# A change to a kernel

A Trainium2 kernel in raw Bass. Each change is traced through the code before it is run; then its result is given, and at the end why.

## The inputs

From the reference program:

~~~python
kernel_name = 'mk_xattn_ffn_d2_seqx_r4_b39f3d'
~~~

The reference program's inputs, by name, type and shape:

~~~text
x: float32 [4, 512, 512]
ctx_2048: float32 [4, 512, 512]
L0_ffn_Wr: float32 [512, 8]
L0_ffn_br: float32 [8]
L0_ffn_W1: float32 [512, 2048]
L0_ffn_b1: float32 [2048]
L0_ffn_W2: float32 [2048, 512]
L0_ffn_b2: float32 [512]
L0_ffn_A1: float32 [8, 16, 512]
L0_ffn_B1: float32 [8, 2048, 16]
L0_ffn_A2: float32 [8, 16, 2048]
L0_ffn_B2: float32 [8, 512, 16]
L1_xattn_Wq: float32 [512, 512]
L1_xattn_bq: float32 [512]
L1_xattn_Wkv: float32 [512, 1024]
L1_xattn_bkv: float32 [1024]
L1_xattn_Wp: float32 [512, 512]
L1_xattn_bp: float32 [512]
L1_ffn_w1: float32 [2048, 512]
L1_ffn_g1: float32 [512]
L1_ffn_w2: float32 [512, 2048]
L1_ffn_g2: float32 [2048]
~~~

## The kernel

This version passes the check below. Parts that the changes do not touch are left out, as marked.

~~~python
from contextlib import ExitStack
# ... lines 2 to 7 stand in the diff
ALU = mybir.AluOpType
ACT = mybir.ActivationFunctionType
AX = mybir.AxisListType.X
RMAX = bass.bass_isa.ReduceOp.max
RADD = bass.bass_isa.ReduceOp.add
P = 128
T = 2048
D = 512
F = 2048
NB = 4
KB = D // P
FB = F // P
TT = T // P
JT = D // P
E = 8
# ... lines 23 to 27 left out
LORA_SCALE = 2.0
# ... lines 29 to 37 left out
class Steps:
    def __init__(self, eng, sem, start=0, apart=None):
        self.eng, self.sem, self.start, self.n, self.apart = eng, sem, start, 0, apart
    def did(self, ins):
        ins.then_inc(self.sem, 1)
        self.n += 1
    def settle(self):
        self.eng.wait_ge(self.sem, self.start + self.n)
    def settle_apart(self):
        self.settle()
        self.eng.sem_inc(self.apart, 1)
    def then(self, ins):
        self.did(ins)
        self.settle()
def bcast(ap, n):
    return ap.unsqueeze(2).to_broadcast([ap.shape[0], ap.shape[1], n])
def blocks(ap, b):
    return ap.rearrange("p (a b) -> p a b", b=b)
def row(ap1, n):
# ... lines 57 to 69 stand in the diff
        def _(pool):
            pool.memset(c["ones"][:, :], 1.0).then_inc(sems["const"], 1)
            pool.memset(c["power"][:, :], -0.5).then_inc(sems["const"], 1)
            pool.wait_ge(sems["const"], 2)
            pool.affine_select(out=c["ident"][:, :], in_=c["ones"][:, :], compare_op=ALU.is_equal, fill=0.0,
                               base=0, pattern=[[-1, P]], channel_multiplier=1).then_inc(sems["const"], 1)
            pool.iota(c["expert"][:, :].rearrange("p (e r) -> p e r", e=E), [[1, E], [0, R]], base=0,
                      channel_multiplier=0, allow_small_or_imprecise_dtypes=True).then_inc(sems["const"], 1)
        @block.vector
        def _(dve):
            dve.wait_ge(sems["const"], 3)
            dve.tensor_copy(c["identb"][:, :], c["ident"][:, :])
def build_cross_quant(nc, c, a, x_in, ctxT, x1_d):
    with ExitStack() as ctx:
        m = Memory(nc, ctx)
        X = m.sb("a_x", [P, JT, D])
        CT = m.sb("a_ctxT", [P, KB, D])
        WV = m.sb("a_wsplit", [P, KB * D])
        Z = m.sb("a_z", [P, JT * D])
# ... lines 89 to 93 left out
        stats = m.sb("a_stats", [P, JT, 6])
        mv = m.sb("a_mv", [P, JT, 2])
        ve = m.sb("a_ve", [P, JT])
        rstd = m.sb("a_rstd", [P, JT])
# ... lines 98 to 105 left out
        ACC = m.ps("a_acc", [P, JT, D])
        x_in_s, ctx_in_s, out_s = m.sem("a_x_in"), m.sem("a_ctx_in"), m.sem("a_x1_out")
        ve_s, rstd_s, aw_s, awr_s = m.sem("a_ve_ready"), m.sem("a_rstd_ready"), m.sem("a_aw_ready"), m.sem("a_awr_ready")
        xq_s, wq_s, tp_s, xqt_s = m.sem("a_xq_ready"), m.sem("a_wq_ready"), m.sem("a_transposed"), m.sem("a_xqT_ready")
        acc_s, x1_s, v_s = m.sem("a_acc_ready"), m.sem("a_x1_ready"), m.sem("a_vector_steps")
        DVE_STEPS = 27
# ... lines 112 to 114 left out
        with nc.Block() as block:
            @block.sync
            def _(sp):
                with sp.Fori(0, NB) as n:
                    sp.wait_ge(x1_s, n + 1)
                    sp.wait_ge(out_s, n * 16 + 16)
                    sp.dma_start(X[:, :, :], x_in[bass.ds(n * D, D), :].rearrange("(j p) k -> p j k", p=P)).then_inc(x_in_s, 16)
                    sp.dma_start(CT[:, :, :], ctxT[:, bass.ds(n * D, D)].rearrange("(k p) n -> p k n", p=P)).then_inc(ctx_in_s, 16)
            @block.scalar
            def _(act):
                act.sem_inc(x1_s, 1)
                act.sem_inc(out_s, 16)
                with act.Fori(0, NB) as n:
                    act.dma_start(WM[:, 0, :], a["w1T"][bass.ds(n * P, P), :]).then_inc(wabs_in, 16)
                    act.dma_start(WM[:, 1, :].rearrange("p (f n) -> p f n", f=4), a["w2T"][bass.ds(n * 4 * P, 4 * P), :].rearrange("(f p) n -> p f n", p=P)).then_inc(wabs_in, 16)
# ... lines 130 to 140 left out
            def _(pool):
                with pool.Fori(0, NB) as n:
                    pool.wait_ge(aw_s, n + 1)
                    pool.sem_inc(c["apart_pool"], 1)
                    pool.partition_all_reduce(awr[:, :], aw[:, :], P, RMAX).then_inc(awr_s, 1)
                    pool.wait_ge(ve_s, n + 1)
                    pool.tensor_tensor(rstd[:, :], ve[:, :], c["power"][:, 0:JT], ALU.pow).then_inc(rstd_s, 1)
            @block.vector
            def _(dve):
                with dve.Fori(0, NB) as n:
                    st = Steps(dve, v_s, n * DVE_STEPS, c["apart_dve"])
                    dve.wait_ge(ctx_in_s, n * 16 + 16)
                    dve.tensor_reduce(aw[:, :], CTb, AX, ALU.max, apply_absolute_value=True).then_inc(aw_s, 1)
                    dve.wait_ge(x_in_s, n * 16 + 16)
# ... lines 155 to 160 left out
                    dve.tensor_scalar(ve[:, :], mv[:, :, 1], LN_EPS, None, ALU.add).then_inc(ve_s, 1)
# ... lines 162 to 171 left out
                    dve.wait_ge(rstd_s, n + 1)
# ... lines 173 to 186 left out
                    dve.wait_ge(acc_s, n + 1)
                    dve.tensor_tensor(X[:, :, :], X[:, :, :], ACC[:, :, :], ALU.add).then_inc(x1_s, 1)
                    assert st.n == DVE_STEPS, st.n
            @block.tensor
            def _(pe):
                with pe.Fori(0, NB) as n:
                    pe.wait_ge(xq_s, n + 1)
                    for k in range(KB):
                        for j in range(JT):
                            last = pe.transpose(TP[:, k, j * P:(j + 1) * P], Z[:, j * D + k * P:j * D + (k + 1) * P],
                                                c["ident"][:, :])
                        last.then_inc(tp_s, 1)
                    pe.wait_ge(wq_s, n + 1)
                    pe.wait_ge(xqt_s, n * KB + KB)
                    for j in range(JT):
                        for k in range(KB):
# ... lines 203 to 228 stand in the diff
        top = m.sb("b_top", [P, JT, 8])
        topi = m.sb("b_topi", [P, JT, 8], U32)
        topf = m.sb("b_topf", [P, JT, 8])
        s4 = m.sb("b_small", [P, 4, JT])
# ... lines 233 to 317 stand in the diff
                    dve.wait_ge(ex_s, n + 1)
                    st.then(dve.tensor_reduce(rsum, ex[:, :, :], AX, ALU.add))
                    st.then(dve.reciprocal(rsum, rsum))
                    st.did(dve.tensor_tensor(pr[:, :, :], ex[:, :, :], bcast(rsum, E), ALU.mult))
                    st.settle_apart()
                    for j in range(JT):
                        st.did(dve.max(top[:, j, :], pr[:, j, :]))
                    st.settle_apart()
                    for j in range(JT):
                        st.did(dve.max_index(topi[:, j, :], top[:, j, :], pr[:, j, :]))
                    st.settle()
                    st.did(dve.tensor_copy(topf[:, :, :], topi[:, :, :]))
                    st.did(dve.tensor_tensor(wsum, top[:, :, 0], top[:, :, 1], ALU.add))
                    st.then(dve.reciprocal(ratio, top[:, :, 0]))
                    st.then(dve.tensor_tensor(ratio, ratio, top[:, :, 1], ALU.mult))
                    for j in range(JT):
                        for k in range(2):
                            dve.tensor_scalar(MK[:, k, j, :], c["expert"][:, :], topf[:, j, k:k + 1], None,
                                              ALU.is_equal).then_inc(mk_s, 1)
# ... lines 337 to 368 stand in the diff
                        st.did(dve.scalar_tensor_tensor(X[:, j, :], ACC[:, j, :], top[:, j, 0:1], X[:, j, :],
# ... lines 370 to 426 stand in the diff
        WQ = m.sb("c_wq", [P, KB, D])
        WK = m.sb("c_wk", [P, KB, D])
        WVV = m.sb("c_wv", [P, KB, D])
        BQ = m.sb("c_bq", [P, D])
        BK = m.sb("c_bk", [P, D])
        BV = m.sb("c_bv", [P, KB])
        CTV = m.sb("c_ctx", [P, NB, KB, D])
# ... lines 434 to 438 left out
        X = m.sb("c_x", [P, 2, D])
        Z = m.sb("c_z", [P, D])
        ZT = m.sb("c_zT", [P, KB, P])
        CT = m.sb("c_ctx_tile", [P, 2, KB, P])
        stats = m.sb("c_stats", [P, 6])
        mv = m.sb("c_mv", [P, 2])
        ve = m.sb("c_ve", [P, 1])
        rstd = m.sb("c_rstd", [P, 1])
# ... lines 447 to 457 left out
        wv_in, w_in = m.sem("c_wv_in"), m.sem("c_w_in")
        cv_in = [m.sem("c_ctx_in_%d" % n) for n in range(NB)]
        x_in, ct_in, vo_s = ([m.sem("c_" + k + p) for p in ("_even", "_odd")] for k in ("x_in", "ctx_tile_in", "v_out"))
        pv_s, vt_s, vtb_s, vtr_s, vi_s = (m.sem("c_v_" + k) for k in ("product", "added", "steps", "transposed", "copied"))
        ve_s, rstd_s, z_s, zp_s, zt_s, pq_s = (m.sem("c_" + k) for k in ("ve_ready", "rstd_ready", "z_ready", "z_transposed", "zT_ready", "qk_product"))
        qf_s, qi_s, qtr_s, qit_s, sk_s, skp_s, out_s = (m.sem("c_" + k) for k in ("qk_added", "qk_steps", "qk_transposed", "qkT_ready", "sk_ready", "sk_transposed", "out"))
        v_s, v2_s = m.sem("c_vector_steps"), m.sem("c_vector_steps_v")
# ... lines 465 to 474 left out
        with nc.Block() as block:
            @block.sync
            def _(sp):
                def load_x(t, par):
                    sp.dma_start(X[:, par, :], x2_d[bass.ds(t * P, P), :]).then_inc(x_in[par], 16)
                def load_ctx(t, par):
                    sp.dma_start(CT[:, par, :, :], a["ctxT"][:, bass.ds(t * P, P)].rearrange("(k p) n -> p k n", p=P)).then_inc(ct_in[par], 16)
# ... lines 482 to 495 left out
                        sp.sem_inc(c["apart_sp"], 1)
                        load_x(i * 2 + par, par)
                        sp.wait_ge(pq_s, i * 2 + (par - 1))
                        sp.sem_inc(c["apart_sp"], 1)
# ... lines 500 to 504 left out
                    pool.tensor_tensor(rstd[:, :], ve[:, :], c["power"][:, 0:1], ALU.pow).then_inc(rstd_s, 1)
# ... lines 506 to 509 left out
                def body(i, par, half, norm, product, quant):
                    t = i + 2
                    if norm:
                        act.wait_ge(zp_s, t + 1)
                        if type(i) is not int or i > -2:
                            act.wait_ge(pq_s, t)
                        act.copy(ZT[:, :, :], blocks(PZ[:, :], P)).then_inc(zt_s, 1)
                    if quant:
                        if par == 0:
                            act.wait_ge(out_s, half * 48 + 48)
                        here = slice(par * P, (par + 1) * P)
                        for n, k in enumerate((1, 0)):
                            act.wait_ge(qtr_s, i * 2 + (n + 3))
                            act.copy(QIT[:, k, :, here], blocks(PTR[:, k, 0:256].bitcast(BF16), P)).then_inc(qit_s, 1)
                        act.wait_ge(skp_s, i + 2)
                        act.copy(SKT[:, here], PSK[:, :]).then_inc(qit_s, 1)
                        if par == 1:
                            act.wait_ge(qit_s, i * 3 + 6)
                            for to, of in ((s["qT"], QIT[:, 0, :, :]), (s["kT"], QIT[:, 1, :, :])):
                                act.dma_start(to[:, :, bass.ds(half * 2 * P, 2 * P)].rearrange("g p t -> p g t"), of).then_inc(out_s, 16)
                            act.dma_start(s["skT"][:, bass.ds(half * 2 * P, 2 * P)], SKT[:, :]).then_inc(out_s, 16)
# ... lines 531 to 555 left out
                    st = Steps(dve, v_s, at, c["apart_dve"])
# ... lines 557 to 559 left out
                        dve.sem_inc(c["apart_dve"], 1)
# ... lines 561 to 660 left out
def build_attention(nc, c, a, s):
# ... lines 662 to 667 left out
    with ExitStack() as ctx:
# ... lines 669 to 699 left out
        sc_s, mx_s, nb_s, exp_s = m.sem("d_scores_ready"), m.sem("d_scaled"), m.sem("d_bias_ready"), m.sem("d_exp_done")
        tr_s, eva_s, evd_s, av_s, o_s, v_s = (m.sem("d_" + k) for k in ("transposed", "copied_by_scalar", "copied_by_vector", "av_done", "o_ready", "vector_steps"))
        with nc.Block() as block:
            def steps(eng, body):
                for g in range(G):
                    for par in range(2):
                        body(g * TT + par, g * TT // 2, par, par, g)
                    with eng.Fori(1, TT // 2 - 1) as i:
                        for par in range(2):
                            body(i * 2 + (g * TT + par), i + g * TT // 2, i * 2 + par, par, g)
                    for par in range(2):
                        body(g * TT + TT - 2 + par, g * TT // 2 + TT // 2 - 1, TT - 2 + par, par, g)
# ... lines 712 to 717 left out
            def first(w):
# ... lines 719 to 729 left out
                    sp.sem_inc(c["apart_sp"], 1)
# ... lines 731 to 748 left out
                        sp.sem_inc(c["apart_sp"], 1)
# ... lines 750 to 809 left out
                def body(w, half, n, par, g):
                    for j in range(HG):
                        exp(w, n, par, g, j)
                        for u in ON_ACT:
                            if (u // 2 + 1) % HG == j and not (j == 0 and first(w)):
                                copy_out(w - 1 if j == 0 else w, u)
# ... lines 816 to 829 left out
                    dve.sem_inc(c["apart_dve"], 1)
# ... lines 831 to 869 left out
                def body(w, half, n, par, g):
                    st = Steps(dve, v_s, w * VS + FIRST)
                    n1, g1 = ahead(n, g, 1)
                    def between(u):
                        if u == 2 and not first(w):
                            output(w - 1, half - 1 + par, 1 - par, st)
                        if u == U:
                            inverse_sums(w, par, st)
                        for v in ON_DVE:
                            if u == v + 2 or (u == U and v + 2 > U):
                                copy_out(w, v)
                    if g1 is not None:
                        scale_tile(w + 1, n1, g1, st, between)
                        st.settle()
                        assert st.n == VS, st.n
                    else:
                        for u in range(U + 1):
                            between(u)
                        output(w, half, par, st)
# ... lines 889 to 935 left out
                def body(w, half, n, par, g):
                    for j in range(HG):
                        transposes(w, 2 * j)
                        transposes(w, 2 * j + 1)
                        k = 1 + (j + 1) // HG
                        _, gk = ahead(n, g, k)
                        for h in range(2):
                            if gk is not None:
                                scores(w + k, half + (par + k) // 2, (par + k) % 2, gk, (2 * j + 2) % U + h)
                            if j >= 1:
                                products(w, 2 * j - 2 + h, g, par)
                            elif not first(w):
                                products(w - 1, U - 2 + h, before(n, g)[1], 1 - par)
# ... lines 949 to 951 left out
def build_output_and_bitlinear(nc, c, a, s, x2_d, out):
    with ExitStack() as ctx:
# ... lines 954 to 959 left out
        X = m.sb("e_x", [P, TT, D])
# ... lines 961 to 963 left out
        stats = m.sb("e_stats", [P, 6])
        mv = m.sb("e_mv", [P, 2])
        ve = m.sb("e_ve", [P, 2])
# ... lines 967 to 983 left out
        PH = m.ps("e_ph", [P, F])
# ... lines 985 to 991 left out
        ve_s, rp_s, m1_s, al_s = (m.sem("e_" + k) for k in ("variance_ready", "power_ready", "largest_ready", "alpha_ready"))
        vh_s, rph_s, m2_s, al3_s = (m.sem("e_" + k) for k in ("hidden_square_ready", "hidden_power_ready", "hidden_largest_ready", "out_factor_ready"))
        xi_s, xp_s, xt_s, h_s, relu_s, sq_s, hg_s, rr_s = (m.sem("e_" + k) for k in (
            "x_steps_ready", "x_transposed", "xT_ready", "h_ready", "relu_ready", "h_squared", "hg_ready", "h_fourth_summed"))
        yi_s, yp_s, yt_s, py_s, y_s = (m.sem("e_" + k) for k in ("h_steps_ready", "h_transposed", "hT_ready", "py_ready", "y_ready"))
        v_s, p_s = m.sem("e_vector_steps"), m.sem("e_pool_steps")
# ... lines 998 to 1008 left out
        with nc.Block() as block:
            @block.sync
            def _(sp):
                sp.dma_start(BP[:, :], row(a["bp"], D)).then_inc(bp_in, 16)
                def load(t, par, half):
                    if type(t) is not int or t > 1:
                        sp.wait_ge(otp_s, t - 1)
                        sp.sem_inc(c["apart_sp"], 1)
                        sp.wait_ge(x_in[par], half * 16)
                        sp.sem_inc(c["apart_sp"], 1)
                    sp.dma_start(OA[:, par, :], s["o"][bass.ds(t * P, P), :]).then_inc(o_in[par], 16)
                    sp.dma_start(X[:, bass.ds(t, 1), :].rearrange("p o n -> p (o n)"), x2_d[bass.ds(t * P, P), :]).then_inc(x_in[par], 16)
                def store(t):
                    sp.wait_ge(y_s, t + 1)
                    sp.sem_inc(c["apart_sp"], 1)
# ... lines 1024 to 1051 left out
                        pool.tensor_tensor(rp[:, 1:2], ve[:, 1:2], c["power"][:, 0:1], ALU.pow).then_inc(rph_s, 1)
# ... lines 1053 to 1056 left out
                        pool.tensor_tensor(rp[:, 0:1], ve[:, 0:1], c["power"][:, 0:1], ALU.pow).then_inc(rp_s, 1)
# ... lines 1058 to 1108 left out
                    st = Steps(dve, v_s, at, c["apart_dve"])
# ... lines 1110 to 1115 left out
                            dve.sem_inc(c["apart_dve"], 1)
# ... lines 1117 to 1147 left out
                        dve.sem_inc(c["apart_dve"], 1)
# ... lines 1149 to 1173 left out
            def _(pe):
                def body(i, par, half, project, hidden, output):
# ... lines 1176 to 1191 left out
                    if hidden:
                        pe.wait_ge(xt_s, i + 1)
                        pe.wait_ge(relu_s, i * 2 + 2)
                        for q in range(F // 512):
# ... lines 1196 to 1198 left out
                            if q % 2 == 1:
                                last.then_inc(h_s, 1)
# ... lines 1201 to 1207 left out
                    if output:
                        if type(i) is not int or i > 1:
                            pe.wait_ge(y_s, i - 1)
                        for f in range(FB):
                            last = pe.matmul(PY[:, :], YIT[:, f, :], W2I[:, f, :], start=(f == 0), stop=(f == FB - 1))
# ... lines 1213 to 1221 left out
def build_program(nc, a, scratch, out, only=None):
    with ExitStack() as ctx:
        m = Memory(nc, ctx)
        c = {"ones": m.sb("ones", [P, P]), "ident": m.sb("ident", [P, P]), "identb": m.sb("identb", [P, P], BF16),
             "expert": m.sb("expert", [P, P]), "power": m.sb("power", [P, 16]),
# ... lines 1227 to 1233 stand in the diff
            build_cross_quant(nc, c, a, a["x"], a["ctxT"], scratch["x1"])
        if only is None or "B" in only:
            build_experts(nc, c, a, scratch["x1"], scratch["x2"])
        if only is None or "C" in only:
            build_projections(nc, c, a, scratch, scratch["x2"])
        c["wp"] = m.sb("wp_scaled", [P, KB, D])
        c["w1i"] = m.sb("w1_steps", [P, KB, F], BF16)
        c["w2i"] = m.sb("w2_steps", [P, FB, D], BF16)
        if only is None or "D" in only:
            build_attention(nc, c, a, scratch)
        if only is None or "E" in only:
# ... lines 1245 to 1277 left out
~~~

## The check

Each version is built for the chip and then run in the instruction-level simulator with its race detector on. The run must end, and the outputs must be finite and agree with the reference within bounds. A version can fail by a data race, a semaphore race, a deadlock, NaN or inf, wrong values, a read of memory that it has not written, or a refusal by the build. The simulator fills memory that was never written with NaN and refuses most reads of bytes that still belong to an earlier tile.

## Change 1, to the kernel above

~~~diff
--- before.py
+++ after.py
@@ -2,6 +2,7 @@
 import concourse.bass as bass
 from concourse import mybir
 F32 = mybir.dt.float32
+F32R = mybir.dt.float32r
 BF16 = mybir.dt.bfloat16
 U16 = mybir.dt.uint16
 U32 = mybir.dt.uint32
@@ -57,13 +58,18 @@
     return ap1.rearrange("(o n) -> o n", o=1).to_broadcast([P, n])
 class Memory:
     def __init__(self, nc, ctx):
-        self.nc, self.ctx = nc, ctx
+        self.nc, self.ctx, self.sems = nc, ctx, []
     def sb(self, name, shape, dt=F32):
         return self.ctx.enter_context(self.nc.sbuf_tensor(name, shape, dt))
     def ps(self, name, shape, dt=F32):
         return self.ctx.enter_context(self.nc.psum_tensor(name, shape, dt))
     def sem(self, name):
-        return self.ctx.enter_context(self.nc.semaphore(name))
+        self.sems.append(self.nc.alloc_semaphore(name))
+        return self.sems[-1]
+    def free_sems(self):
+        self.nc.clear_and_free_semaphores(self.sems)
+        with self.nc.Block():
+            pass
 def build_constants(nc, sems, c):
     with nc.Block() as block:
         @block.gpsimd
@@ -203,26 +209,33 @@
                             last = pe.matmul(ACC[:, j, :], XQT[:, k, j * P:(j + 1) * P], CT[:, k, :],
                                              start=(k == 0), stop=(k == KB - 1))
                     last.then_inc(acc_s, 1)
+        m.free_sems()
 def build_experts(nc, c, a, x1_d, x2_d):
     with ExitStack() as ctx:
         m = Memory(nc, ctx)
         W1 = m.sb("b_w1", [P, KB, F])
         W2 = m.sb("b_w2", [P, FB, D])
-        A1T = m.sb("b_a1T", [P, KB, P])
         B1 = m.sb("b_b1cat", [P, F])
         A2T = m.sb("b_a2T", [P, FB, P])
-        B2 = m.sb("b_b2cat", [P, D])
-        WR = m.sb("b_wr", [P, KB, E])
+        W1S = m.sb("b_w1_split", [P, 2, 2, KB, P])
+        B1S = m.sb("b_b1_split", [P, 2, 2, P])
+        W2S = m.sb("b_w2_split", [P, 2, 2, D])
+        A2S = m.sb("b_a2_split", [P, 2, 2, P])
+        A1S = m.sb("b_a1_split", [P, 2, KB, P])
+        B2S = m.sb("b_b2_split", [P, 2, D])
+        WRS = m.sb("b_wr_split", [P, 2, KB * E])
         BR = m.sb("b_br", [P, E])
         BIAS1 = m.sb("b_bias1", [P, FB])
         BIAS2 = m.sb("b_bias2", [P, D])
         X = m.sb("b_x", [P, JT, D])
         Z = m.sb("b_z", [P, JT, D])
-        ZT = m.sb("b_zT", [P, KB, D])
+        ZTS = m.sb("b_zT_split", [P, 2, KB, D])
         stats = m.sb("b_stats", [P, JT, 6])
         mv = m.sb("b_mv", [P, JT, 2])
         ve = m.sb("b_ve", [P, JT])
         rstd = m.sb("b_rstd", [P, JT])
+        t2p_s = m.sem("b_t2_product")
+        lgt_s, lgc_s = m.sem("b_logitsT"), m.sem("b_logitsT_copied")
         lg = m.sb("b_logits", [P, JT, E])
         ex = m.sb("b_exp", [P, JT, E])
         pr = m.sb("b_probs", [P, JT, E])
@@ -233,85 +246,161 @@
         mxl, rsum, ratio, wsum = s4[:, 0, :], s4[:, 1, :], s4[:, 2, :], s4[:, 3, :]
         MK = m.sb("b_mask", [P, 2, JT, P], BF16)
         MT = m.sb("b_maskT", [P, 2, D], BF16)
-        DG = m.sb("b_diag", [P, JT, P])
         RB = m.sb("b_ratio_bcast", [P, D])
-        T1 = m.sb("b_t1", [P, 2, D])
-        AG = m.sb("b_gelu", [P, 2, 2, D])
-        MIX = m.sb("b_mix", [P, 2, D])
-        T2 = m.sb("b_t2", [P, 2, D])
+        TS = m.sb("b_t_split", [P, 2, 2, D])
+        AGS = m.sb("b_gelu_split", [P, 2, 2, 2, D])
+        MIXS = m.sb("b_mix_split", [P, 2, 2, D])
+        WHOLE = m.sb("b_whole", [P, 2, D])
+        MIX = m.sb("b_mix", [P, D])
+        DG = blocks(MIX[:, :], P)
+        LGT = WHOLE[0:E, 0, :]
         ACC = m.ps("b_acc", [P, JT, D])
         PT2 = m.ps("b_pt2", [P, 2, D])
         PH = m.ps("b_ph", [P, 2, D])
-        w_in, x_in_s, out_s = m.sem("b_w_in"), m.sem("b_x_in"), m.sem("b_x2_out")
-        ve_s, rstd_s, z_s, zp_s, zt_s = (m.sem("b_" + k) for k in ("ve_ready", "rstd_ready", "z_ready", "z_transposed", "zT_ready"))
-        lg_s, sh_s, ex_s, mk_s, mkp_s, mt_s = (m.sem("b_" + k) for k in ("logits", "shifted", "exp_done", "mask_ready", "mask_transposed", "maskT_ready"))
-        rb_s, t1_s, t1m_s = m.sem("b_ratio_product"), m.sem("b_t1_product"), m.sem("b_t1_masked")
-        h_s, g_s, mix_s, down_s = m.sem("b_h_ready"), m.sem("b_gelu_ready"), m.sem("b_mix_ready"), m.sem("b_down_done")
-        t2m_s, acc_s, x2_s, v_s = m.sem("b_t2_masked"), m.sem("b_acc_ready"), m.sem("b_x2_ready"), m.sem("b_vector_steps")
-        DVE_STEPS = 57
-        WLOADS = 10
+        small_in, z_in, x_in_s, out_s = m.sem("b_small_in"), m.sem("b_z_in"), m.sem("b_x_in"), m.sem("b_x2_out")
+        w_in = [m.sem("b_w_in_%d" % q) for q in range(4)]
+        ve_s, rstd_s, z_s, zp_s, zh_s, zl_s = (m.sem("b_" + k) for k in ("ve_ready", "rstd_ready", "z_ready", "z_transposed", "zT_high", "zT_low"))
+        sh0_s, sl0_s = m.sem("b_small_high"), m.sem("b_small_low")
+        lg_s, sh_s, ex_s, mk_s, mkp_s = (m.sem("b_" + k) for k in ("logits", "shifted", "exp_done", "mask_ready", "mask_transposed"))
+        rb_s, t1_s, t1r_s, th_s, t1m_s = (m.sem("b_" + k) for k in ("ratio_product", "t1_product", "t1_masked", "t_high", "t1_split"))
+        w1h_s, b1h_s, w2h_s = (m.sem("b_" + k) for k in ("w1_high", "b1_high", "w2_high"))
+        w1s_s, b1s_s, w2s_s, w1_s = (m.sem("b_" + k) for k in ("w1_split_ready", "b1_split_ready", "w2_split_ready", "w1_used"))
+        h_s, g_s, gh_s, mx_s, mh_s, lo_s, down_s = (m.sem("b_" + k) for k in (
+            "h_ready", "gelu_ready", "gelu_high", "mix_ready", "mix_high", "low_ready", "down_done"))
+        t2r_s, t2m_s, acc_s, x2_s, v_s = (m.sem("b_" + k) for k in ("t2_masked", "t2_split", "acc_ready", "x2_ready", "vector_steps"))
+        LN_AT, POW_AT, Z_AT, BIAS_AT = 2, 4, 6, 10
+        SMALL = ((WRS[:, :, :], X[:, 2, 0:KB * E]), (B2S[:, :, :], X[:, 1, :]), (A1S[:, :, :, :].rearrange("p h k e -> p h (k e)"), X[:, 0, :]))
+        W1B = lambda f: W1[:, :, f * P:(f + 1) * P]
+        def minus(eng, out, x, y):
+            return eng.tensor_tensor(out.bitcast(F32R), x, y, ALU.subtract)
+        def steps(eng, body):
+            with eng.Fori(0, NB - 1) as n:
+                body(n, True)
+            body(NB - 1, False)
         with nc.Block() as block:
             @block.sync
             def _(sp):
-                def load(to, of):
-                    sp.dma_start(to, of).then_inc(w_in, 16)
-                sp.dma_start(X[:, :, :], x1_d[0:D, :].rearrange("(j p) k -> p j k", p=P)).then_inc(x_in_s, 16)
-                load(WR[:, :, :], a["Wr"].rearrange("(k p) e -> p k e", p=P))
-                load(BR[:, :], row(a["br"], E))
-                load(A1T[:, :, :], a["A1T"].rearrange("(k p) e -> p k e", p=P))
-                load(BIAS1[:, :], a["b1"])
-                load(W1[:, :, :], a["W1"].rearrange("(k p) f -> p k f", p=P))
-                load(B1[:, :], a["B1c"])
-                load(A2T[:, :, :], a["A2T"].rearrange("(f p) e -> p f e", p=P))
-                load(W2[:, :, :], a["W2"].rearrange("(f p) d -> p f d", p=P))
-                load(B2[:, :], a["B2c"])
-                load(BIAS2[:, :], row(a["b2"], D))
-                with sp.Fori(1, NB) as n:
-                    sp.wait_ge(out_s, n * 16)
-                    sp.dma_start(X[:, :, :], x1_d[bass.ds(n * D, D), :].rearrange("(j p) k -> p j k", p=P)).then_inc(x_in_s, 16)
+                rows = lambda n: x1_d[bass.ds(n * D, D), :].rearrange("(j p) k -> p j k", p=P)
+                sp.dma_start(Z[:, :, :], rows(0)).then_inc(z_in, 16)
+                for to, of in ((X[:, 2, 0:KB * E].rearrange("p (k e) -> p k e", e=E), a["Wr"].rearrange("(k p) e -> p k e", p=P)),
+                               (BR[:, :], row(a["br"], E)), (blocks(X[:, 0, :], P), a["A1T"].rearrange("(k p) e -> p k e", p=P)),
+                               (BIAS1[:, :], a["b1"]), (X[:, 1, :], a["B2c"]), (BIAS2[:, :], row(a["b2"], D))):
+                    sp.dma_start(to, of).then_inc(small_in, 16)
+                for q in range(4):
+                    cols, fs = slice(q * F // 4, (q + 1) * F // 4), slice(q * FB // 4, (q + 1) * FB // 4)
+                    for to, of in ((W1[:, :, cols], a["W1"][:, cols].rearrange("(k p) f -> p k f", p=P)), (B1[:, cols], a["B1c"][:, cols]),
+                                   (W2[:, fs, :], a["W2"][cols, :].rearrange("(f p) d -> p f d", p=P)),
+                                   (A2T[:, fs, :], a["A2T"][cols, :].rearrange("(f p) e -> p f e", p=P))):
+                        sp.dma_start(to, of).then_inc(w_in[q], 16)
+                sp.wait_ge(sl0_s, 3)
+                sp.dma_start(X[:, :, :], rows(0)).then_inc(x_in_s, 16)
+                def body(n, follows):
+                    if follows:
+                        sp.wait_ge(zp_s, n * KB + KB)
+                        sp.dma_start(Z[:, :, :], rows(n + 1)).then_inc(z_in, 16)
+                    sp.wait_ge(x2_s, n + 2)
+                    sp.sem_inc(c["apart_sp"], 1)
+                    sp.dma_start(x2_d[bass.ds(n * D, D), :].rearrange("(j p) k -> p j k", p=P), X[:, :, :]).then_inc(out_s, 16)
+                    sp.wait_ge(out_s, n * 16 + 16)
+                    if follows:
+                        sp.sem_inc(c["apart_sp"], 1)
+                        sp.dma_start(X[:, :, :], rows(n + 1)).then_inc(x_in_s, 16)
+                steps(sp, body)
             @block.gpsimd
             def _(pool):
-                with pool.Fori(0, NB) as n:
-                    pool.wait_ge(ve_s, n + 1)
-                    pool.tensor_tensor(rstd[:, :], ve[:, :], c["power"][:, 0:JT], ALU.pow).then_inc(rstd_s, 1)
+                def low(to, of):
+                    return minus(pool, to(1), of, to(0))
+                def low_w1(f, count):
+                    pool.wait_ge(w1h_s, count + 1)
+                    low(lambda h: W1S[:, f % 2, h, :, :], W1B(f % FB)).then_inc(w1s_s, 1)
+                def low_b1(f, count):
+                    pool.wait_ge(b1h_s, count + 1)
+                    low(lambda h: B1S[:, f % 2, h, :], B1[:, f % FB * P:(f % FB + 1) * P]).then_inc(b1s_s, 1)
+                power = lambda count: (pool.wait_ge(ve_s, count), pool.tensor_tensor(
+                    rstd[:, :], ve[:, :], c["power"][:, 0:JT], ALU.pow).then_inc(rstd_s, 1))
+                power(1)
+                for f in range(2):
+                    low_w1(f, f)
+                    low_b1(f, f)
+                def body(n, follows):
+                    for f in range(FB):
+                        u = n * FB + f
+                        if f + 2 < FB or follows:
+                            low_w1(f + 2, u + 2)
+                        pool.wait_ge(w2h_s, u * 2 + 2)
+                        low(lambda h: W2S[:, f % 2, h, :], W2[:, f, :]).then_inc(w2s_s, 1)
+                        low(lambda h: A2S[:, f % 2, h, :], A2T[:, f, :]).then_inc(w2s_s, 1)
+                        if f + 2 < FB or follows:
+                            low_b1(f + 2, u + 2)
+                        if f == POW_AT and follows:
+                            power(n + 2)
+                steps(pool, body)
             @block.scalar
             def _(act):
-                act.wait_ge(w_in, 16 * WLOADS)
-                with act.Fori(0, NB) as n:
+                act.sem_inc(down_s, 2)
+                act.sem_inc(x2_s, 1)
+                def high(to, of):
+                    return act.copy(to.bitcast(F32R), of)
+                def start(n):
                     for k in range(KB):
                         act.wait_ge(zp_s, n * KB + k + 1)
-                        act.copy(ZT[:, k, :], ACC[:, k, :]).then_inc(zt_s, 1)
+                        high(ZTS[:, 0, k, :], PH[:, k % 2, :]).then_inc(zh_s, 1)
+                start(0)
+                act.wait_ge(small_in, 16 * 6)
+                for t, whole in SMALL:
+                    high(t[:, 0, :], whole).then_inc(sh0_s, 1)
+                def body(n, follows):
+                    act.wait_ge(lgt_s, n + 1)
+                    act.copy(LGT, PT2[0:E, 0, :]).then_inc(lgc_s, 1)
                     act.wait_ge(sh_s, n + 1)
                     act.activation(ex[:, :, :], lg[:, :, :], ACT.Exp).then_inc(ex_s, 1)
+                    for k in range(2):
+                        act.wait_ge(t1r_s, n * 2 + k + 1)
+                        high(TS[:, 0, k, :], WHOLE[:, k, :]).then_inc(th_s, 1)
                     for f in range(FB):
+                        u = n * FB + f
                         for k in range(2):
-                            act.wait_ge(h_s, n * (2 * FB) + 2 * f + k + 1)
-                            if k == 0 and f >= 2:
-                                act.wait_ge(down_s, n * FB + f - 1)
-                            act.activation(AG[:, f % 2, k, :], PH[:, f % 2, :], ACT.Gelu_apprx_tanh,
+                            act.wait_ge(h_s, u * 2 + k + 1)
+                            if f >= 1:
+                                act.wait_ge(lo_s, u * 3 + (k - 2))
+                            act.activation(WHOLE[:, k, :], PH[:, f % 2, :], ACT.Gelu_apprx_tanh,
                                            bias=BIAS1[:, f:f + 1]).then_inc(g_s, 1)
-                    act.wait_ge(x2_s, n + 1)
-                    act.dma_start(x2_d[bass.ds(n * D, D), :].rearrange("(j p) k -> p j k", p=P), X[:, :, :]).then_inc(out_s, 16)
-                act.wait_ge(out_s, 16 * NB)
+                            act.wait_ge(g_s, u * 2 + k + 1)
+                            act.wait_ge(down_s, u + 1)
+                            high(AGS[:, f % 2, 0, k, :], WHOLE[:, k, :]).then_inc(gh_s, 1)
+                        act.wait_ge(mx_s, u + 1)
+                        high(MIXS[:, f % 2, 0, :], MIX[:, :]).then_inc(mh_s, 1)
+                    act.wait_ge(t2r_s, n + 1)
+                    high(TS[:, 0, 0, :], WHOLE[:, 0, :]).then_inc(th_s, 1)
+                    if follows:
+                        start(n + 1)
+                steps(act, body)
             @block.vector
             def _(dve):
-                dve.wait_ge(w_in, 16 * WLOADS)
-                with dve.Fori(0, NB) as n:
-                    st = Steps(dve, v_s, n * DVE_STEPS, c["apart_dve"])
-                    dve.wait_ge(x_in_s, n * 16 + 16)
+                def low(t, whole):
+                    return minus(dve, t[:, 1], whole, t[:, 0])
+                def mean_and_variance(n, st):
+                    dve.wait_ge(z_in, n * 16 + 16)
+                    dve.sem_inc(c["apart_dve"], 1)
                     for j in range(JT):
-                        st.did(dve.bn_stats(stats[:, j, :], X[:, j, :]))
+                        st.did(dve.bn_stats(stats[:, j, :], Z[:, j, :]))
                     st.settle_apart()
                     for j in range(JT):
                         st.did(dve.bn_aggr(mv[:, j, :], stats[:, j, :]))
                     st.settle()
                     dve.tensor_scalar(ve[:, :], mv[:, :, 1], LN_EPS, None, ALU.add).then_inc(ve_s, 1)
+                def normalise(n):
                     dve.wait_ge(rstd_s, n + 1)
                     for j in range(JT):
-                        dve.tensor_scalar(Z[:, j, :], X[:, j, :], mv[:, j, 0:1], rstd[:, j:j + 1],
+                        dve.tensor_scalar(Z[:, j, :], Z[:, j, :], mv[:, j, 0:1], rstd[:, j:j + 1],
                                           ALU.subtract, ALU.mult).then_inc(z_s, 1)
+                def start(n):
+                    for k in range(KB):
+                        dve.wait_ge(zh_s, n * KB + k + 1)
+                        minus(dve, ZTS[:, 1, k, :], PH[:, k % 2, :], ZTS[:, 0, k, :]).then_inc(zl_s, 1)
+                def router(n, st):
                     dve.wait_ge(lg_s, n + 1)
-                    st.then(dve.tensor_tensor(lg[:, :, :], blocks(PH[:, 0, 0:JT * E], E),
+                    st.then(dve.tensor_tensor(lg[:, :, :], blocks(PT2[:, 0, 0:JT * E], E),
                                               BR[:, :].unsqueeze(1).to_broadcast([P, JT, E]), ALU.add))
                     st.then(dve.tensor_reduce(mxl, lg[:, :, :], AX, ALU.max))
                     dve.tensor_tensor(lg[:, :, :], lg[:, :, :], bcast(mxl, E), ALU.subtract).then_inc(sh_s, 1)
@@ -337,32 +426,80 @@
                         dve.tensor_scalar(DG[:, j, :], c["ident"][:, :], ratio[:, j:j + 1], None,
                                           ALU.mult).then_inc(mk_s, 1)
                     dve.wait_ge(mkp_s, n + 1)
-                    st.did(dve.tensor_copy(MT[:, :, :], PT2[:, :, 0:D // 2].bitcast(BF16)))
+                    st.did(dve.tensor_copy(MT[:, :, :], ACC[:, 1:3, 0:D // 2].bitcast(BF16)))
                     dve.wait_ge(rb_s, n + 1)
                     st.did(dve.tensor_copy(RB[:, :], ACC[:, 0, :]))
                     dve.wait_ge(t1_s, n + 1)
                     st.settle()
+                    dve.scalar_tensor_tensor(WHOLE[:, 0, :], PT2[:, 1, :], LORA_SCALE, MT[:, 0, :], ALU.mult, ALU.mult).then_inc(t1r_s, 1)
+                    st.did(dve.scalar_tensor_tensor(WHOLE[:, 1, :], PT2[:, 1, :], LORA_SCALE, MT[:, 1, :], ALU.mult, ALU.mult))
+                    st.settle()
+                    dve.wait_ge(t1r_s, n * 2 + 1)
+                    dve.tensor_tensor(WHOLE[:, 1, :], WHOLE[:, 1, :], WHOLE[:, 0, :], ALU.subtract).then_inc(t1r_s, 1)
+                    dve.wait_ge(t1r_s, n * 2 + 2)
                     for k in range(2):
-                        st.did(dve.scalar_tensor_tensor(T1[:, k, :], PH[:, 1, :], LORA_SCALE, MT[:, k, :],
-                                                        ALU.mult, ALU.mult))
+                        dve.wait_ge(th_s, n * 3 + k + 1)
+                        low(TS[:, :, k, :], WHOLE[:, k, :]).then_inc(t1m_s, 1)
+                def high_w1(f):
+                    dve.tensor_copy(W1S[:, f % 2, 0, :, :].bitcast(F32R), W1B(f % FB)).then_inc(w1h_s, 1)
+                def high_b1(f):
+                    dve.tensor_copy(B1S[:, f % 2, 0, :].bitcast(F32R), B1[:, f % FB * P:(f % FB + 1) * P]).then_inc(b1h_s, 1)
+                first = Steps(dve, v_s, 0, c["apart_dve"])
+                mean_and_variance(0, first)
+                normalise(0)
+                start(0)
+                for n, (t, whole) in enumerate(SMALL):
+                    dve.wait_ge(sh0_s, n + 1)
+                    low(t, whole).then_inc(sl0_s, 1)
+                dve.wait_ge(w_in[0], 64)
+                for f in range(2):
+                    high_w1(f)
+                    high_b1(f)
+                PER_STEP = 55
+                def body(n, follows):
+                    st = Steps(dve, v_s, n * PER_STEP + first.n, c["apart_dve"])
+                    router(n, st)
+                    for f in range(FB):
+                        u = n * FB + f
+                        mix, gelu = MIXS[:, f % 2, :, :], AGS[:, f % 2, :, :, :]
+                        dve.wait_ge(w_in[(f + 2) % FB * 4 // FB], 64)
+                        if f + 2 < FB or follows:
+                            dve.wait_ge(w1_s, u + 1)
+                            high_w1(f + 2)
+                        dve.wait_ge(down_s, u + 1)
+                        dve.tensor_copy(W2S[:, f % 2, 0, :].bitcast(F32R), W2[:, f, :]).then_inc(w2h_s, 1)
+                        dve.tensor_copy(A2S[:, f % 2, 0, :].bitcast(F32R), A2T[:, f, :]).then_inc(w2h_s, 1)
+                        dve.wait_ge(g_s, u * 2 + 2)
+                        if f >= 1:
+                            dve.wait_ge(lo_s, u * 3)
+                        st.then(dve.tensor_tensor(MIX[:, :], WHOLE[:, 1, :], RB[:, :], ALU.mult))
+                        dve.tensor_tensor(MIX[:, :], MIX[:, :], WHOLE[:, 0, :], ALU.add).then_inc(mx_s, 1)
+                        if f + 2 < FB or follows:
+                            dve.wait_ge(h_s, u * 2 + 2)
+                            high_b1(f + 2)
+                        for k in range(2):
+                            dve.wait_ge(gh_s, u * 2 + k + 1)
+                            low(gelu[:, :, k, :], WHOLE[:, k, :]).then_inc(lo_s, 1)
+                        dve.wait_ge(mh_s, u + 1)
+                        low(mix, MIX[:, :]).then_inc(lo_s, 1)
+                        if follows and f == LN_AT:
+                            mean_and_variance(n + 1, st)
+                        if follows and f == Z_AT:
+                            normalise(n + 1)
+                        if f == BIAS_AT:
+                            dve.wait_ge(x_in_s, n * 16 + 16)
+                            for j in range(JT):
+                                st.did(dve.scalar_tensor_tensor(X[:, j, :], BIAS2[:, :], wsum[:, j:j + 1], X[:, j, :], ALU.mult, ALU.add))
+                    dve.wait_ge(t2p_s, n + 1)
+                    st.did(dve.scalar_tensor_tensor(WHOLE[:, 1, :], PT2[:, 1, :], LORA_SCALE, MT[:, 1, :], ALU.mult, ALU.mult))
+                    st.did(dve.scalar_tensor_tensor(WHOLE[:, 0, :], PT2[:, 0, :], LORA_SCALE, MT[:, 0, :], ALU.mult, ALU.mult))
                     st.settle()
-                    dve.tensor_tensor(T1[:, 1, :], T1[:, 1, :], T1[:, 0, :], ALU.subtract).then_inc(t1m_s, 1)
-                    for f in range(FB):
-                        dve.wait_ge(g_s, n * (2 * FB) + 2 * f + 2)
-                        if f >= 2:
-                            dve.wait_ge(down_s, n * FB + f - 1)
-                        st.then(dve.tensor_tensor(MIX[:, f % 2, :], AG[:, f % 2, 1, :], RB[:, :], ALU.mult))
-                        dve.tensor_tensor(MIX[:, f % 2, :], MIX[:, f % 2, :], AG[:, f % 2, 0, :], ALU.add).then_inc(mix_s, 1)
-                    dve.wait_ge(down_s, n * FB + FB)
-                    st.did(dve.tensor_tensor(T2[:, 0, :], PT2[:, 0, :], MT[:, 0, :], ALU.mult))
-                    st.did(dve.tensor_tensor(T2[:, 1, :], PT2[:, 1, :], MT[:, 1, :], ALU.mult))
-                    st.settle()
-                    st.then(dve.tensor_tensor(T2[:, 1, :], T2[:, 1, :], RB[:, :], ALU.mult))
-                    st.then(dve.tensor_tensor(T2[:, 0, :], T2[:, 0, :], T2[:, 1, :], ALU.add))
-                    dve.tensor_scalar(T2[:, 0, :], T2[:, 0, :], LORA_SCALE, None, ALU.mult).then_inc(t2m_s, 1)
-                    for j in range(JT):
-                        st.did(dve.scalar_tensor_tensor(X[:, j, :], BIAS2[:, :], wsum[:, j:j + 1], X[:, j, :],
-                                                        ALU.mult, ALU.add))
+                    st.then(dve.tensor_tensor(WHOLE[:, 1, :], WHOLE[:, 1, :], RB[:, :], ALU.mult))
+                    dve.tensor_tensor(WHOLE[:, 0, :], WHOLE[:, 0, :], WHOLE[:, 1, :], ALU.add).then_inc(t2r_s, 1)
+                    dve.wait_ge(th_s, n * 3 + 3)
+                    low(TS[:, :, 0, :], WHOLE[:, 0, :]).then_inc(t2m_s, 1)
+                    if follows:
+                        start(n + 1)
                     st.settle()
                     dve.wait_ge(acc_s, n + 1)
                     for j in range(JT):
@@ -370,57 +507,94 @@
                                                         ALU.mult, ALU.add))
                     st.settle()
                     dve.sem_inc(x2_s, 1)
-                    assert st.n == DVE_STEPS, st.n
+                    assert not follows or st.n == PER_STEP, st.n
+                steps(dve, body)
             @block.tensor
             def _(pe):
-                pe.wait_ge(w_in, 16 * WLOADS)
-                with pe.Fori(0, NB) as n:
+                def product(out, left, right, start, stop, again=False):
+                    r = lambda t: t.bitcast(F32R)
+                    pe.matmul(out, r(left[0]), r(right[0]), start=start, stop=False, skip_group_check=again)
+                    pe.matmul(out, r(left[1]), r(right[0]), start=False, stop=False, skip_group_check=again)
+                    return pe.matmul(out, r(left[0]), r(right[1]), start=False, stop=stop, skip_group_check=again)
+                both = lambda of: (of(0), of(1))
+                zT = lambda k: both(lambda h: ZTS[:, h, k, :])
+                def start(n):
                     pe.wait_ge(z_s, n * JT + JT)
                     for k in range(KB):
+                        if k >= 2:
+                            pe.wait_ge(zl_s, n * KB + k - 1)
                         for j in range(JT):
-                            last = pe.transpose(ACC[:, k, j * P:(j + 1) * P], Z[:, j, k * P:(k + 1) * P], c["ident"][:, :])
+                            last = pe.transpose(PH[:, k % 2, j * P:(j + 1) * P], Z[:, j, k * P:(k + 1) * P], c["ident"][:, :])
                         last.then_inc(zp_s, 1)
-                    pe.wait_ge(zt_s, n * KB + KB)
+                def w1(n, f):
+                    u = n * FB + f
+                    pe.wait_ge(w1s_s, u + 1)
+                    if f >= 2:
+                        pe.wait_ge(g_s, u * 2 - 2)
+                    for k in range(KB):
+                        last = product(PH[:, f % 2, :], both(lambda h: W1S[:, f % 2, h, k, :]), zT(k), k == 0, False)
+                    last.then_inc(w1_s, 1)
+                def adapter(n, f, k):
+                    product(PH[:, f % 2, :], both(lambda h: B1S[:, f % 2, h, :]), both(lambda h: TS[:, h, k, :]),
+                            False, True, k == 1).then_inc(h_s, 1)
+                def down(n, f):
+                    u = n * FB + f
+                    pe.wait_ge(w2s_s, u * 2 + 2)
+                    pe.wait_ge(lo_s, u * 3 + 2)
+                    for k in range(2):
+                        last = product(PT2[:, k, :], both(lambda h: A2S[:, f % 2, h, :]), both(lambda h: AGS[:, f % 2, h, k, :]), f == 0, f == FB - 1)
+                    if f == FB - 1:
+                        last.then_inc(t2p_s, 1)
+                    pe.wait_ge(lo_s, u * 3 + 3)
                     for j in range(JT):
-                        for k in range(KB):
-                            last = pe.matmul(PH[:, 0, j * E:(j + 1) * E], ZT[:, k, j * P:(j + 1) * P], WR[:, k, :],
-                                             start=(k == 0), stop=(k == KB - 1))
+                        last = product(ACC[:, j, :], both(lambda h: MIXS[:, f % 2, h, j * P:(j + 1) * P]), both(lambda h: W2S[:, f % 2, h, :]), f == 0, False)
+                    last.then_inc(down_s, 1)
+                start(0)
+                pe.wait_ge(sl0_s, 3)
+                def body(n, follows):
+                    pe.wait_ge(zl_s, n * KB + KB)
+                    for k in range(KB):
+                        last = product(PT2[0:E, 0, :], both(lambda h: WRS[:, h, k * E:(k + 1) * E]), zT(k), k == 0, k == KB - 1)
+                    last.then_inc(lgt_s, 1)
+                    for k in range(KB):
+                        last = product(PT2[:, 1, :], both(lambda h: A1S[:, h, k, :]), zT(k), k == 0, k == KB - 1)
+                    last.then_inc(t1_s, 1)
+                    pe.wait_ge(lgc_s, n + 1)
+                    pe.sem_inc(c["apart_pe"], 1)
+                    for j in range(JT):
+                        last = pe.transpose(PT2[:, 0, j * E:(j + 1) * E], LGT[:, j * P:(j + 1) * P], c["ident"][0:E, 0:E])
                     last.then_inc(lg_s, 1)
-                    for k in range(KB):
-                        last = pe.matmul(PH[:, 1, :], A1T[:, k, :], ZT[:, k, :], start=(k == 0), stop=(k == KB - 1))
-                    last.then_inc(t1_s, 1)
+                    w1(n, 0)
+                    w1(n, 1)
                     pe.wait_ge(mk_s, n * 3 * JT + 3 * JT)
+                    pe.wait_ge(x2_s, n + 1)
                     for k in range(2):
                         for j in range(JT):
-                            last = pe.transpose(PT2[:, k, j * P // 2:(j + 1) * P // 2].bitcast(BF16), MK[:, k, j, :], c["identb"][:, :])
+                            last = pe.transpose(ACC[:, 1 + k, j * P // 2:(j + 1) * P // 2].bitcast(BF16), MK[:, k, j, :], c["identb"][:, :])
                     last.then_inc(mkp_s, 1)
                     for j in range(JT):
                         last = pe.matmul(ACC[:, 0, j * P:(j + 1) * P], c["ones"][:, :], DG[:, j, :], start=True, stop=True)
                     last.then_inc(rb_s, 1)
-                    def down(f):
-                        pe.wait_ge(mix_s, n * FB + f + 1)
-                        for j in range(JT):
-                            pe.matmul(ACC[:, j, :], MIX[:, f % 2, j * P:(j + 1) * P], W2[:, f, :], start=(f == 0), stop=False)
-                        for k in range(2):
-                            last = pe.matmul(PT2[:, k, :], A2T[:, f, :], AG[:, f % 2, k, :], start=(f == 0), stop=(f == FB - 1))
-                        last.then_inc(down_s, 1)
-                    pe.wait_ge(t1m_s, n + 1)
                     for f in range(FB):
-                        if f >= 2:
-                            pe.wait_ge(g_s, n * (2 * FB) + 2 * (f - 2) + 2)
-                        for k in range(KB):
-                            pe.matmul(PH[:, f % 2, :], W1[:, k, f * P:(f + 1) * P], ZT[:, k, :], start=(k == 0), stop=False)
-                        pe.matmul(PH[:, f % 2, :], B1[:, f * P:(f + 1) * P], T1[:, 0, :], start=False, stop=True).then_inc(h_s, 1)
+                        u = n * FB + f
+                        if f == 0:
+                            pe.wait_ge(t1m_s, n * 2 + 2)
+                        pe.wait_ge(b1s_s, u + 1)
+                        adapter(n, f, 0)
+                        if 1 <= f < FB - 1:
+                            w1(n, f + 1)
+                        pe.wait_ge(g_s, u * 2 + 1)
+                        adapter(n, f, 1)
                         if f >= 1:
-                            down(f - 1)
-                        pe.wait_ge(g_s, n * (2 * FB) + 2 * f + 1)
-                        pe.matmul(PH[:, f % 2, :], B1[:, f * P:(f + 1) * P], T1[:, 1, :], start=False, stop=True,
-                                  skip_group_check=True).then_inc(h_s, 1)
-                    down(FB - 1)
+                            down(n, f - 1)
+                    down(n, FB - 1)
+                    if follows:
+                        start(n + 1)
                     pe.wait_ge(t2m_s, n + 1)
                     for j in range(JT):
-                        last = pe.matmul(ACC[:, j, :], T2[:, 0, j * P:(j + 1) * P], B2[:, :], start=False, stop=True)
+                        last = product(ACC[:, j, :], both(lambda h: TS[:, h, 0, j * P:(j + 1) * P]), both(lambda h: B2S[:, h, :]), False, True)
                     last.then_inc(acc_s, 1)
+                steps(pe, body)
 def build_projections(nc, c, a, s, x2_d):
     with ExitStack() as ctx:
         m = Memory(nc, ctx)
@@ -1227,7 +1401,7 @@
              "wabs": m.sb("weight_sums", [P, 2, NB]), "mw": m.sb("weight_means", [P, 5]),
              "sq": m.sb("query_scales", [P, TT, H]), "sv": m.sb("value_scales", [P, KB]),
              "apart_dve": m.sem("apart_dve"), "apart_pool": m.sem("apart_pool"),
-             "apart_sp": m.sem("apart_sp")}
+             "apart_sp": m.sem("apart_sp"), "apart_pe": m.sem("apart_pe")}
         sems = {"const": m.sem("const")}
         build_constants(nc, sems, c)
         if only is None or "A" in only:
~~~

### Trace

1. The hunks in order.
- `F32R` dtype is added.
- `Memory.sem` uses `alloc_semaphore`; `free_sems` clears and frees, then an empty Block. `build_cross_quant` calls it at its end.
- `build_experts` buffers: split pairs `W1S, B1S, W2S, A2S, A1S, B2S, WRS, ZTS, TS, AGS, MIXS`; `WHOLE`, `MIX`; `DG` aliases `MIX`, `LGT` aliases `WHOLE[0:E,0,:]`. PSUM stays 4+2+2 banks.
- Every engine's program in B is rewritten around three-product float32r matmuls.
- `apart_pe` is added in `build_program`.

2. Space. In KiB per partition: W1 32, W2 32, B1 8, A2T 8, W1S 8, B1S 2, W2S 8, A2S 2, A1S 4, B2S 4, WRS 0.25, BIAS2 2, X 8, Z 8, ZTS 16, MK 2, MT 2, RB 2, TS 8, AGS 16, MIXS 8, WHOLE 4, MIX 2. These come to about 186.25, with small tiles under 2. Constants: ones, ident and expert 1.5, identb 0.25, the rest small; the left-out constant lines cannot be summed. The limit named by the Trainium skill is about 208 KiB, so about 17 KiB of slack remains. PSUM is 8 banks.

3. Is semaphore release complete? A calls `m.free_sems()`, placed after the Block, so all A's engines have joined. B's printed diff ends with `steps(pe, body)` followed directly by `def build_projections`, with no `free_sems` in B or C. B has about 50 semaphores: listed names are t2p, lgt, lgc (3), four plus four w_in (8), 6, 2, 5, 5, 3, 4, 7, 5, about 48. C, by its lines, has 2+4+6+5+6+7+2, about 32. D adds about 12 plus hidden ones, E about 40 plus hidden. A's 20 or so are freed. The total stays about 150 of the 256 on the core, of which some are reserved, and A's are cleared for reuse. Closed by counts, D's and E's hidden names aside.

4. Initial signals: ACT does `sem_inc(down_s, 2)` and `sem_inc(x2_s, 1)`. `down_s` is then incremented by PE; `x2_s` by DVE. Can two increments meet one wait? DVE first waits `down_s >= 1` at u=0, met only by ACT's 2, while PE's first down follows `w2s_s >= 2`, which follows `w2h_s`, after that wait. ACT's wait `down_s >= u+1` at u=0 follows its own increment. PE's `x2_s >= 1` precedes DVE's first increment, which follows `acc_s`. Ordered. SP's `x2_s >= n+2` at n=0 needs 2: one from each, and the DVE one is causally after the ACT one (DVE's waits depend on ACT's later `zh_s`). Closed.

5. Prologue. SP loads `Z` (z_in 16), six small loads into `X` regions (small_in 96), then quarter loads 4x16=64 each on w_in[q]. DVE: z_in 16, stats, `ve_s` 1; pool `power(1)` waits 1; `normalise(0)` waits rstd_s 1, z_s reaches 4. PE `start(0)`: z_s>=4; k=0 and 1 into PH banks 0 and 1; k=2 waits zl_s>=1; k=3 waits zl_s>=2. ACT copies to `ZTS[:,0,k]` after zp_s; DVE subtracts after zh_s. ACT and DVE read one bank in turn. ACT then waits small_in 96 and makes three highs; DVE lows, sl0_s 3. SP reloads `X` after sl0_s 3, which follows sh0_s. DVE waits w_in[0]>=64 and makes W1 f=0,1, whose columns 0..255 lie in quarter 0. Pool follows w1h_s and b1h_s: low_w1(0), low_b1(0), low_w1(1), low_b1(1), matching DVE order. Closed.

6. Router. PE: zl_s>=4, logits into PT2[0:8, bank 0], lgt_s; t1 into PT2 bank 1, t1_s. ACT copies PT2 bank 0 to `LGT` while PE writes bank 1. PE waits lgc_s 1, transposes `LGT` [8,128] to [128,8] with an 8x8 identity, fp32 out. For n=1, PE's logit write to PT2 bank 0 follows zl_s 8, and DVE's `start(n+1)` follows its T2 reads of PT2. `LGT` at n=1 overwrites `WHOLE[:,0]`: DVE's low(TS) reader precedes DVE `start`, whose zl_s precedes lgt_s. Closed.

7. `w1(n,0)`, `w1(n,1)` write PH 0 and 1 after zl_s n*4+4, with w1s_s 1 and 2. `DG` writes go into MIX while MIX's last reader from the former trip is DVE's own low(mix) and ACT's mh copy, with `lo_s` waited by PE and acc_s by DVE later. mk_s>=12: 8 masks and 4 DG. Masks go into ACC banks 1 and 2, ratio into bank 0; `x2_s>=n+1` orders this after DVE's earlier ACC reads. DVE reads MT and RB. The down for f=0 writes ACC after `lo_s>=3`, which follows RB on DVE. MIX is overwritten at f=0 after g_s; DG's reader PE signalled rb_s. Closed.

8. T1: `WHOLE[:,0]` and `[:,1]` written; the first signals t1r_s n*2+1, then the difference n*2+2. ACT highs wait n*2+1, n*2+2; th_s per trip is 3; DVE waits n*3+1, n*3+2. t1m_s per trip 2, PE n*2+2. Does ACT's high of k=0 race with the difference? Both only read WHOLE 0. ACT's first Gelu into WHOLE[:,0] waits h_s 1, after adapter(0), after t1m_s 2. Closed.

9. Main loop, f=0: PE adapter(0,0) h_s 1; Gelu, g_s 1; PE adapter(0,1) after g_s>=1, h_s 2; Gelu g_s 2. But ACT between waits: after Gelu k=0 it highs AGS (gh_s 1), then k=1. DVE waits `w_in[0]`, w1_s>=1, high_w1(2) into slot 0, down_s>=1, W2S, A2S, then g_s>=2, MIX, mx_s; h_s>=2, high_b1(2); lows after gh_s 1, 2; mh_s 1. ACT's mx_s>=1 follows gh_s 2. Acyclic. PE at f=1: b1s_s 2, adapter, w1(2) waits w1s_s 3 and g_s>=2; then adapter(1,1) waits g_s>=3; ACT's Gelu u=1,k=0 waits lo_s>=1, k=1 lo_s>=2. down(0) follows: lo_s 2 then 3.

10. At f=1 `w1_s>=2` guards slot 1; the b1 slot waits h_s u*2+2. AGS slot f%2 is reused at u=2 with down_s>=3, i.e. 1 real down, so down(0). MIXS slot likewise: its high follows that wait. DVE at u=2 waits down_s>=3 for W2S slot 0; PE issues down(0) after adapter(1,1), before needing f=2. Pool's low W2S follows w2h. Pool order: low_w1(f+2), w2s, low_b1(f+2); DVE order: w1h, w2h, b1h. Matches. MIX at u=1 waits lo_s>=3 (own low) and ACT's read precedes mh_s. WHOLE guards: k=0 waits lo_s u*3-2, which is low 0 of u-1, while DVE's MIX reads precede it. Closed.

11. Weight quarters: wait `w_in[(f+2)%16//4]`. At f=2, quarter 1 covers W1 tile 4 and B1 tile 4. W2 f=2 lies in quarter 0, loaded earlier by the prologue wait; f=14, 15 wrap to quarter 0 while W2 f=14 was waited at f=12. Pool reads follow DVE's signals. The accumulation group in PH f%2 is closed by the stop=True of `adapter(…,0)`, and k=1 continues with `skip_group_check`. For f=1, bank 1's group is open while bank 0 works; separate banks. ACC's groups are in separate banks.

12. Last f=15: w1 skipped; down(14), down(15) with t2p_s. `start(n+1)` transposes into PH 0 and 1: the last Gelu readers. PH 0 (f=14) g_s 29, 30: adapter(15,1) waits g_s u*2+1=31, after 30. PH 1: Gelu of f=15 k=1 is g_s 32; down(15) waited lo_s u*3+2, which follows gh_s and so g_s 32. For zl_s: k>=2 waits DVE start, which comes after t2m on DVE; ACT `start(n+1)` follows its th. DVE needs t2p_s and th_s, none needing PE's transposes. Closed. w1 for n+1 f=0 needs no wait as f<2 and PH lows are covered by zl_s.

13. W1S prefetch at f=14, 15 with follows: counts u+2 cross trips; w1_s u+1 matches. Z: SP reloads after zp_s; DVE at f=2 stats, Pool power after f=4, normalise at f=6. Pool at f=4 waits ve_s n+2, issued at DVE f=2. z_in shared by one transfer at a time. SP, before waiting zp_s at n=1, needs x2_s; the n=1 zp_s occurs in trip 0's end. Closed. X bias at f=10 waits x_in_s n*16+16; SP reloads after out_s. SP's final out_s wait is at n=3.

14. Step count PER_STEP=55. mean_and_variance 4+4=8. Router: add, max (2); ex reduce, reciprocal, pr (3); max 4, max_index 4; topf, wsum, ratio two (4): 17. MT, RB 2, T1 one: 20. Loop: MIX 16, LN 8, bias 4: 48. T2: WHOLE 1, WHOLE 0, RB multiply 3: 51. X adds 4: 55. Matches; first.n=8.

15. float32r legality: writers are bitcast to F32R outputs; operands of `minus` read `to(0)` as F32, which holds rounded values. PE reads only F32R-written tiles. Moving `A1S`, `TS`, `ZTS` contiguous, `W1S` stationary 128 columns; `WRS` 8 columns. `low(t)` for SMALL: `t[:,1]` is 2-D after rearrange and whole matches. Pool's operands are SBUF only. `is_equal` masks and bf16 transposes are unchanged in kind.

16. Forecast: no fault found. Riskiest access is `start(n+1)` writing PH 1 under the last Gelu, closed by `pe.wait_ge(lo_s, u * 3 + 2)` in `down`. The unseen builder rules for float32r and the remaining hidden lines leave some doubt. The version is expected to pass.

Verdict before the run: it passes the check (chance of passing: 77 in 100).

### Result

The version passed the check.

## Why change 1 passed

A near version failed with a semaphore race:

~~~text
SemaphoreRace: PE (I-2603) waits for semaphore $118 b_z_ready >= 4 but is not ordered after Pool (I-362) (cleared it to 0), which can make it false again: on hardware the wait may pass before that, after it, or never.
~~~

From that version to this one:

~~~diff
--- before.py
+++ after.py
@@ -69,4 +69,6 @@
     def free_sems(self):
         self.nc.clear_and_free_semaphores(self.sems)
+        with self.nc.Block():
+            pass
 def build_constants(nc, sems, c):
     with nc.Block() as block:
~~~

`m.free_sems()` at the end of `build_cross_quant` is the riskiest place. It returns A's semaphores through `clear_and_free_semaphores(self.sems)`, and `build_experts` then allocates its own. PE's program in B opens with `start(0)`, whose first line is `pe.wait_ge(z_s, n * JT + JT)`, that is `b_z_ready >= 4`.

The near version differs only by lacking the two lines `with self.nc.Block():` / `pass`. Its message names that wait on PE, and Pool's clear of the same semaphore, $118. So a Pool instruction does the clearing, and without those lines nothing orders PE's wait after it. The wait could be met and then undone, or, on hardware, pass before the clear, after it, or never. That $118 had belonged to one of A's semaphores is likely; the message does not print its former name.

The deciding rule, from the message, is that a wait in a later phase must be ordered after an earlier phase's clear that can falsify it. The empty Block supplies that order: with it the check passes, so the waits in B on a cleared semaphore are evidently ordered after the clear. How the Block synchronises the engines is not printed. A chip run of either version: not run.

Step 14's count of 55 for `PER_STEP` holds on recount.

The trace in hindsight. The outcome was right, but the risk the near version exposes was never closed. Step 3 decided it: it stops at "cleared for reuse" and "Closed by counts", without asking what orders Pool's clear before B's waits; step 1 had listed the empty Block.

False steps:
- Step 3: "E about 40 plus hidden"; the printed names are 4+4+8+5+2 = 23. "D adds about 12 plus hidden ones"; printed 10. A's "20 or so" is 14 printed; the rest is left out, so that total was partly a guess.
- Step 5: "six small loads into `X` regions"; three go to `X`, the others to `BR`, `BIAS1` and `BIAS2`.
- Step 15: "PE reads only F32R-written tiles"; PE also reads `Z`, `LGT`, `MK`, `DG`, `c["ones"]` and the identities. "Moving `A1S`"; it is the left, stationary operand, and `TS` is the left operand too in the last product with `B2S`.
- Step 7: "DVE reads MT and RB"; at that point DVE reads `ACC` and writes `MT` and `RB`.

The pass settles the builder's acceptance of the float32r operands and the semaphore total.

To carry over. When a phase clears and frees semaphores that a later phase may be given, find what orders the clearing engine's instruction before every other engine's first wait in that later phase; counting the semaphores does not answer this.
